# A change to a kernel

A Trainium2 kernel in Tile. Each change is traced through the code before it is run; then its result is given, and at the end why.

## The inputs

From the reference program:

~~~python
kernel_name = 'mk_sandwich_d1_jaxref_r4_adb6c4'
~~~

The reference program's inputs, by name, type and shape:

~~~text
L0_attn_hidden_states: float32 [4, 1024, 256]
L0_attn_attention_mask: float32 [4, 256]
L0_attn_rel_embeddings: float32 [128, 256]
L0_attn_Wq: float32 [256, 256]
L0_attn_bq: float32 [256]
L0_attn_Wk: float32 [256, 256]
L0_attn_bk: float32 [256]
L0_attn_Wv: float32 [256, 256]
L0_attn_bv: float32 [256]
L0_attn_Wo: float32 [256, 256]
L0_attn_bo: float32 [256]
L0_attn_ln_scale: float32 [256]
L0_attn_ln_bias: float32 [256]
L0_ffn_W1: float32 [8, 256, 1024]
L0_ffn_b1: float32 [8, 1024]
L0_ffn_W2: float32 [8, 1024, 256]
L0_ffn_b2: float32 [8, 256]
L0_ffn_Wr: float32 [256, 8]
L0_ffn_br: float32 [8]
~~~

## The kernel

This version passes the check below. Parts that the changes do not touch are left out, as marked.

~~~python
import math
from contextlib import ExitStack
import concourse.bass as bass
import concourse.tile as tile
from concourse import mybir
from concourse._compat import with_exitstack
F32 = mybir.dt.float32
AF = mybir.ActivationFunctionType
ALU = mybir.AluOpType
AX = mybir.AxisListType
PSUM = bass.MemoryType.PSUM
DRAM = bass.MemoryType.DRAM
P = 128
B, S, C = 4, 1024, 256
NH, D = 16, 16
HP = 32
NG = 4
GH = 4
NT = S // P
NTOK = B * S
SPAN = 64
E, FF = 8, 1024
NFC = FF // P
KC = C // P
W = 512
WIN = 3 * P
TW = 255
TC, TP = P, P
HI, LO = 55, 455
QB = 4
NQ = NT // QB
KM = 21
VW = 24
TB = P
NF = -(-((B - 1) * S - E * (TB - 1)) // TB)
NB = (NTOK + E * (TB - 1)) // TB
SLOTS = E * NTOK + NTOK
I32 = mybir.dt.int32
SCALE = 1.0 / math.sqrt(D * 3)
# ... lines 40 to 47 left out
):
# ... lines 49 to 51 left out
    const = ctx.enter_context(tc.tile_pool(name="const", bufs=1))
    small = ctx.enter_context(tc.tile_pool(name="small", bufs=4))
    ident = const.tile([P, P], F32, name="ident")
    nc.sync.dma_start(out=ident, in_=ident_d)
    half = const.tile([P, NT], F32, name="half")
    nc.gpsimd.memset(half, -0.5)
    hbm = ctx.enter_context(tc.tile_pool(name="hbm", bufs=1, space=DRAM))
    x1h = hbm.tile([NTOK + P, C], F32, name="x1h")
    x1a = hbm.tile([NTOK - S, C], F32, name="x1a")
    lists = hbm.tile([SLOTS, 1], I32, name="lists")
    b1h = hbm.tile([E, P, NFC], F32, name="b1h")
    dh = hbm.tile([E, C], F32, name="dh")
    rt = ctx.enter_context(tc.tile_pool(name="rt", bufs=1))
    def stats(agg, src):
        st = small.tile([P, 6], F32, name="st")
        nc.vector.bn_stats(out=st, in_=src)
        nc.vector.bn_aggr(out=agg, in_=st)
    def rsqrt(agg, n, eps):
        ve = small.tile([P, NT], F32, name="ve")
        rs = small.tile([P, NT], F32, name="rs")
        nc.vector.tensor_scalar(ve[:, :n], agg[:, :n, 1], eps, None, ALU.add)
        nc.gpsimd.tensor_tensor(rs[:, :n], ve[:, :n], half[:, :n], ALU.pow)
        return rs
    def normalize(dst, src, agg, rs, i):
        nc.vector.tensor_scalar(dst, src, agg[:, i, 0:1], rs[:, i : i + 1], ALU.subtract, ALU.mult)
    with ExitStack() as ax:
        wts = ax.enter_context(tc.tile_pool(name="wts", bufs=1))
        wq = wts.tile([P, KC, NG * P], F32, name="wq")
        wk = wts.tile([P, KC, NG * P], F32, name="wk")
        wv = wts.tile([P, KC, C], F32, name="wv")
        wo = wts.tile([P, KC, C], F32, name="wo")
        tab = wts.tile([P, NG, 2, TW + 1], F32, name="tab")
        bias = wts.tile([P, NG, 3], F32, name="bias")
        keep = wts.tile([P, 2], F32, name="keep")
        obb = wts.tile([P, 4, C], F32, name="obb")
        mask = wts.tile([P, 2, P], F32, name="mask")
        m4 = wts.tile([P, QB, P], F32, name="m4")
        p_u = ax.enter_context(tc.tile_pool(name="p_u", bufs=7, space=PSUM))
        p_v = ax.enter_context(tc.tile_pool(name="p_v", bufs=1, space=PSUM))
        xin = ax.enter_context(tc.tile_pool(name="xin", bufs=3))
        xts = ax.enter_context(tc.tile_pool(name="xts", bufs=1))
        dram = ax.enter_context(tc.tile_pool(name="dram", bufs=1, space=DRAM))
        xrh = dram.tile([NTOK, C], F32, name="xrh")
        shifts = [[dram.tile([P, GH, W], F32, name=f"shift{n}{m}") for m in range(2)] for n in range(3)]
        def unit():
            return p_u.tile([P, 512], F32, name="u")
        xT = {}
        begun = {}
        def load(b, t, pool=xin):
            xt = begun[b, t] = pool.tile([P, 2, C], F32, name="xt")
            nc.sync.dma_start(out=xt, in_=x_t[b][:, t : t + 2, :])
        def prep(b, t):
            xt = begun[b, t]
            agg = small.tile([P, NT, 2], F32, name="agg")
            for n in range(2):
                stats(agg[:, n, :], xt[:, n, :])
            begun[b, t] = xt, agg, rsqrt(agg, 2, 1e-5)
        def prep1(b, t):
            xt, agg, rs = begun[b, t]
            for n in range(2):
                normalize(xt[:, n, :], xt[:, n, :], agg, rs, n)
            begun[b, t] = xt
        def prep2(b, t):
            xt = begun.pop((b, t))
            if t == 0:
                xT[b] = xts.tile([P, KC, S], F32, name="xT")
# ... lines 118 to 127 left out
        wr = rt.tile([P, KC, E], F32, name="wr")
        brb = rt.tile([P, E], F32, name="brb")
        iota = rt.tile([P, E], F32, name="iota")
        ebase = rt.tile([P, E], F32, name="ebase")
        ones_m = rt.tile([P, P], F32, name="ones_m")
        before = rt.tile([P, P], F32, name="before")
        ids = rt.tile([P, B * NT], I32, name="ids")
        count = rt.tile([P, E], F32, name="count")
        rb = rt.tile([P, E * NFC], F32, name="rb")
        drow = rt.tile([E, C], F32, name="drow")
        dsum = rt.tile([P, C], F32, name="dsum")
        four = rt.tile([P, E], F32, name="four")
        num_e = rt.tile([P, E], F32, name="num_e")
        steps = rt.tile([P, B * NT], F32, name="steps")
        behind_t = rt.tile([P, B * NT], F32, name="behind_t")
        ahead_t = rt.tile([P, B * NT], F32, name="ahead_t")
        def route_setup(sp):
# ... lines 145 to 168 left out
            pad = sp.tile([P, SLOTS // P], I32, name="pad")
            nc.gpsimd.memset(pad, NTOK)
            nc.sync.dma_start(out=lists.rearrange("(p n) o -> p (n o)", p=P), in_=pad)
        def clear(sp):
            zero = sp.tile([P, GH, W - TW - P], F32, name="zero")
            nc.gpsimd.memset(zero, 0.0)
            for pair in shifts:
                for dt, c0 in zip(pair, (TC, TP)):
                    nc.sync.dma_start(out=dt[:, :, :c0], in_=zero[:, :, :c0])
                    nc.sync.dma_start(out=dt[:, :, c0 + TW :], in_=zero[:, :, : W - TW - c0])
            nc.sync.dma_start(out=x1h[NTOK:, :], in_=zero[:, :2, :P])
        def others_setup(sp):
            b1r = sp.tile([E * NFC, P], F32, name="b1r")
            nc.sync.dma_start(out=b1r, in_=b1_d.rearrange("e (f p) -> (e f) p", p=P))
            b2r = sp.tile([E, C], F32, name="b2r")
# ... lines 184 to 186 left out
            b1c = sp.tile([P, E * NFC], F32, name="b1c")
# ... lines 188 to 193 left out
        with tc.tile_pool(name="setup", bufs=1) as sp:
            relr = sp.tile([P, C], F32, name="relr")
            nc.sync.dma_start(out=relr, in_=rel_d)
            raw = sp.tile([P, 2, KC, C], F32, name="raw")
            nc.sync.dma_start(out=raw[:, 1], in_=wk_d.rearrange("(k p) c -> p k c", p=P))
            brow = sp.tile([1, 2, C], F32, name="brow")
            for n, d in enumerate((bq_d, bk_d)):
                nc.sync.dma_start(out=brow[:, n, :], in_=d.rearrange("(o c) -> o c", o=1))
            hot = sp.tile([P, 2, W], F32, name="hot")
            nc.sync.dma_start(out=hot[:, 0, :], in_=hotc_d)
            nc.sync.dma_start(out=hot[:, 1, :], in_=hotp_d)
            gmask = sp.tile([P, NG], F32, name="gmask")
            nc.sync.dma_start(out=gmask, in_=gmask_d)
            nc.sync.dma_start(out=raw[:, 0], in_=wq_d.rearrange("(k p) c -> p k c", p=P))
            for t in range(0, NT, 2):
                load(0, t, sp if t == 6 else xin)
            for n, d in enumerate((bo_d, lns_d, lnb_d, bv_d)):
                nc.sync.dma_start(out=obb[:, n, :], in_=d.partition_broadcast(P))
# ... lines 212 to 221 left out
            bpad = sp.tile([1, 2, NH, HP], F32, name="bpad")
# ... lines 223 to 226 left out
            bcol = sp.tile([P, 2, NG], F32, name="bcol")
# ... lines 228 to 235 left out
            row = sp.tile([P, 5], F32, name="row")
# ... lines 237 to 240 left out
            relT = sp.tile([P, KC, P], F32, name="relT")
# ... lines 242 to 245 left out
            posk = sp.tile([P, NG * P], F32, name="posk")
# ... lines 247 to 251 left out
            far = sp.tile([P, 2, NG, 2], F32, name="far")
            mix = sp.tile([P, 2, NG, P], F32, name="mix")
# ... lines 254 to 275 left out
            for n, w in enumerate((wq, wk)):
                for g in range(NG):
# ... lines 278 to 280 left out
                    wT = turned[n, g] = sp.tile([P, KC, P], F32, name="wT", bufs=2 * NG)
# ... lines 282 to 316 left out
        ctp = ax.enter_context(tc.tile_pool(name="ctp", bufs=1))
        two = ax.enter_context(tc.tile_pool(name="two", bufs=3))
        stg = ax.enter_context(tc.tile_pool(name="stg", bufs=1))
        blk_p = ax.enter_context(tc.tile_pool(name="blk", bufs=4))
        inner = ax.enter_context(ExitStack())
        qkp = inner.enter_context(tc.tile_pool(name="qkp", bufs=2))
        vp = inner.enter_context(tc.tile_pool(name="vp", bufs=NG + 1))
        ring = inner.enter_context(tc.tile_pool(name="ring", bufs=4))
        ptp = inner.enter_context(tc.tile_pool(name="ptp", bufs=2))
        pv = p_v.tile([P, 512], F32, name="pv")
        nc.vector.memset(pv, 0.0)
        proj = {}
        def project(n, what, t):
            b, g = divmod(n, NG)
            gs, ts = slice(g * P, (g + 1) * P), slice(t, t + 512)
            if (n, what) not in proj:
                for m in ("q",) if what == "q" else ("k", "k_hi"):
                    proj[n, m] = qkp.tile([P, S - 2 * P if m == "k_hi" else S], F32, name=m)
            w = wq if what == "q" else wk
            pm = unit()
            for kc in range(KC):
                nc.tensor.matmul(pm, lhsT=w[:, kc, gs], rhs=xT[b][:, kc, ts], start=(kc == 0), stop=(kc == KC - 1))
            if what == "q":
                nc.scalar.activation(proj[n, "q"][:, ts], pm, AF.Identity, bias=bias[:, g, 0:1], scale=SCALE)
            else:
                tl = min(t + 512, S - 2 * P)
                nc.scalar.activation(
# ... lines 344 to 347 left out
        def values(b, t):
            if t == 0:
                vals[b] = []
                for g in range(NG):
                    v = vp.tile([P, NT, GH, VW], F32, name="v")
                    nc.gpsimd.memset(v[:, :, :, D:], 0.0)
                    nc.gpsimd.memset(v[:, :, :, D : D + 1], 1.0)
                    vals[b].append(v)
            pm = unit()
            for j in range(2):
# ... lines 358 to 370 left out
        def tables(u):
# ... lines 372 to 382 left out
            st = stg.tile([P, GH, 2, TW + 1], F32, name="stage")
            for h in range(GH):
                nc.scalar.copy(st[:, h].rearrange("p m w -> p (m w)"), us[h][:, : 2 * (TW + 1)])
            en = small.tile([P, 2, GH], F32, name="ends")
# ... lines 387 to 390 left out
        def skewed(u, m):
            dt = shifts[u % 3][m]
            near[u, m] = nr = ring.tile([P, GH, WIN], F32, name=("qpos", "kpos")[m], bufs=(2, 4)[m])
            skew = bass.AP(tensor=dt.tensor, offset=dt.offset + P - 1, ap=[[GH * W - 1, P], [W, GH], [1, WIN]])
            nc.sync.dma_start(out=nr, in_=skew)
        def mend(u, m):
            if u % NT != (0, NT - 1)[m]:
                for h in range(GH):
                    w = near[u, m][:, h, (0, 2 * P)[m] : (P, 3 * P)[m]]
                    nc.vector.scalar_tensor_tensor(w, mask[:, m, :], ends[u][:, m, h : h + 1], w, ALU.mult, ALU.add)
        kept, most = {}, {}
        def runs(i):
# ... lines 403 to 405 left out
            if x0 + 4 > NT:
                xs.insert(0, (NT - 4, x0, True))
            else:
                xs.insert(0, (z, x0 + 4, False))
            lo, hi = min(x0, NT - 4), x0 + 4
            ys = []
            if lo > 0:
                ys.append((0, lo, True))
            if hi < NT:
                ys.append((hi, NT, False))
            return xs, ys
        banks = {}
        def turn_x(u):
            n, i = divmod(u, NT)
            a, z = max(i - 1, 0), min(i + 2, NT)
            us = banks["x", u] = [unit() for _ in range(GH)]
            for h in range(GH):
                for c in range(a, z):
                    at = (i - c + 1) * P
                    nc.tensor.matmul(
                        us[h][:, (c - a) * P : (c - a + 1) * P], lhsT=near[u - i + c, 1][:, h, at : at + P], rhs=ident,
                        start=(c == a), stop=False, is_transpose=True,
                    )
        def first_x(u):
# ... lines 430 to 432 left out
            xs, _ = runs(i)
            us = banks.pop(("x", u))
            for c0, c1, small_k in xs:
                for h in range(GH):
                    r = h * HP
                    at = 0 if c0 == a else nw
                    nc.tensor.matmul(
                        us[h][:, at : at + (c1 - c0) * P], lhsT=proj[n, "q"][r : r + HP, i * P : (i + 1) * P],
                        rhs=proj[n, "k_hi" if small_k else "k"][r : r + HP, c0 * P : c1 * P],
                        start=False, stop=(c0 == a),
                    )
            kept[u] = ring.tile([P, GH, WIN], F32, name="kept", bufs=5)
            most[u] = small.tile([P, GH, 3], F32, name="mx")
            banks["n", u] = us
        def near_x(u, h0, h1):
            n, i = divmod(u, NT)
            a, z = max(i - 1, 0), min(i + 2, NT)
            nw, w0 = (z - a) * P, (a - i + 1) * P
            us, sn, mx = banks["n", u], kept[u], most[u]
            for h in range(h0, h1):
                nc.vector.tensor_tensor_reduce(
                    out=sn[:, h, w0 : w0 + nw], in0=us[h][:, :nw], in1=near[u, 0][:, h, w0 : w0 + nw],
                    scale=1.0, scalar=-3.0e38, op0=ALU.add, op1=ALU.max, accum_out=mx[:, h, 0:1],
                )
                nc.vector.tensor_reduce(mx[:, h, 1:2], us[h][:, nw:], AX.X, ALU.max)
        def first_y(u):
            n, i = divmod(u, NT)
            a, z = max(i - 1, 0), min(i + 2, NT)
            nw, w0 = (z - a) * P, (a - i + 1) * P
            _, ys = runs(i)
            us = [unit() for _ in range(GH)]
            at = 0
            for c0, c1, small_k in ys:
                for h in range(GH):
                    r = h * HP
                    nc.tensor.matmul(
                        us[h][:, at : at + (c1 - c0) * P], lhsT=proj[n, "q"][r : r + HP, i * P : (i + 1) * P],
                        rhs=proj[n, "k_hi" if small_k else "k"][r : r + HP, c0 * P : c1 * P], start=True, stop=True,
                    )
                at += (c1 - c0) * P
            mx = most.pop(u)
            for h in range(GH):
                nc.vector.tensor_reduce(mx[:, h, 2:3], us[h], AX.X, ALU.max)
            nc.vector.tensor_reduce(m4[:, i % QB, KM - 1 :: HP], mx, AX.X, ALU.max, negate=True)
            for h in range(GH):
                w = kept[u][:, h, w0 : w0 + nw]
                j = h * HP + KM - 1
                nc.gpsimd.tensor_scalar(w, w, m4[:, i % QB, j : j + 1], 1.0, ALU.add, ALU.mult)
        def maxima(blk):
            pm = unit()
            for t in range(QB):
                nc.tensor.transpose(pm[:, t * P : (t + 1) * P], m4[:, t, :], ident)
            return pm
        def add_maxima(blk, pm):
            n, qb = divmod(blk, NQ)
            w = proj[n, "q"][:, qb * 512 : (qb + 1) * 512]
            nc.vector.tensor_tensor(w, w, pm, ALU.add)
        def turn_near(blk, c):
            n, qb = divmod(blk, NQ)
            t0 = qb * QB
            us = banks["s", blk, c] = [unit() for _ in range(GH)]
            a, z = max(c - 1, t0), min(c + 2, t0 + QB)
            for h in range(GH):
                for t in range(a, z):
                    at = (c - t + 1) * P
                    nc.tensor.matmul(
                        us[h][:, (t - t0) * P : (t - t0 + 1) * P], lhsT=kept[n * NT + t][:, h, at : at + P], rhs=ident,
                        start=(t == a), stop=False, is_transpose=True,
                    )
        def second(blk, c):
            n, qb = divmod(blk, NQ)
            t0 = qb * QB
            us = banks.pop(("s", blk, c))
            a, z = max(c - 1, t0), min(c + 2, t0 + QB)
            todo = []
            if a >= z:
                todo.append((t0, t0 + QB, t0 > c))
            else:
                if a > t0:
                    todo.append((t0, a, False))
                if z < t0 + QB:
                    todo.append((z, t0 + QB, True))
            for f0, f1, small_k in todo:
                for h in range(GH):
                    r = h * HP
                    nc.tensor.matmul(
                        us[h][:, (f0 - t0) * P : (f1 - t0) * P],
                        lhsT=proj[n, "k_hi" if small_k else "k"][r : r + HP, c * P : (c + 1) * P],
                        rhs=proj[n, "q"][r : r + HP, f0 * P : f1 * P], start=(a >= z), stop=True,
                    )
            pt = ptp.tile([P, GH, 512], F32, name="pt")
            for h in range(GH):
                nc.scalar.activation(pt[:, h, :], us[h], AF.Exp)
            return pt
        ctxs = {}
        def attend(blk, c, pt, first, last):
            n, qb = divmod(blk, NQ)
            b, g = divmod(n, NG)
            for h in range(GH):
                nc.tensor.matmul(
                    pv[h * HP : h * HP + VW, :], lhsT=vals[b][g][:, c, h, :], rhs=pt[:, h, :], start=first, stop=last
                )
            if not last:
                return
            sv = two.tile([P, 512], F32, name="sv")
            nc.scalar.copy(sv, pv)
            tails.append((blk, sv))
        tails = []
        def divide(blk, sv):
            n, qb = divmod(blk, NQ)
            b, g = divmod(n, NG)
            if b not in ctxs:
                ctxs[b] = ctp.tile([P, NT, C], F32, name="ctx")
            pm = unit()
            for t in range(QB):
                nc.tensor.transpose(pm[:, t * P : (t + 1) * P], sv[:, t * P : (t + 1) * P], ident)
            pw = pm.rearrange("p (t h e) -> p t h e", t=QB, e=HP)
            rc = small.tile([P, QB, GH], F32, name="rc")
            nc.vector.reciprocal(rc, pw[:, :, :, D])
            for t in range(QB):
                nc.vector.tensor_tensor(
                    ctxs[b][:, qb * QB + t, g * GH * D : (g + 1) * GH * D].rearrange("p (h e) -> p h e", e=D),
                    pw[:, t, :, :D], rc[:, t, :].unsqueeze(2).to_broadcast([P, GH, D]), ALU.mult,
                )
            if g == NG - 1:
                finish(b, qb)
        def others(e):
            w2 = []
            for n in range(2):
                w2.append(ctp.tile([P, NFC // 2, C], F32, name="w2", tag="o", bufs=2))
                nc.sync.dma_start(
                    out=w2[n], in_=w2_d[e, n * FF // 2 : (n + 1) * FF // 2].rearrange("(f p) c -> p f c", p=P)
                )
            lift = small.tile([P, NFC, HP], F32, name="lift", bufs=2)
            nc.vector.memset(lift, 0.0)
            nc.vector.tensor_copy(lift[:, :, :E], rb[:, e * NFC : (e + 1) * NFC].unsqueeze(2).to_broadcast([P, NFC, E]))
            nc.vector.memset(lift[:, :, e : e + 1], 0.0)
            begun[e] = w2, lift
        def others2(e):
            w2, lift = begun.pop(e)
            pm = unit()
            for f in range(NFC):
                r = f % 4 * HP
                nc.tensor.matmul(
                    pm[r : r + HP, :C], lhsT=lift[:, f, :], rhs=w2[f // 4][:, f % 4, :], start=(f < 4), stop=(f >= 4)
                )
            nc.vector.tensor_tensor(dsum, dsum, pm[:, :C], ALU.add)
            if e == E - 1:
                pm = unit()
                nc.tensor.matmul(pm[:E, :C], lhsT=four, rhs=dsum, start=True, stop=True)
                nc.vector.tensor_tensor(drow, drow, pm[:E, :C], ALU.add)
                nc.sync.dma_start(out=dh, in_=drow)
        queue = []
        def finish(b, hf):
            HT = NT // 2
            t_0 = hf * HT
            ctx_, o = ctxs[b], ctp.tile([P, HT, C], F32, name="o", bufs=2)
            agg = [small.tile([P, HT, 2], F32, name=f"agg{n}", bufs=2) for n in range(3)]
            rs, keep_ = {}, {}
            def turn(t):
                pm = unit()
                for n in range(2):
                    for k in range(KC):
                        at = (n * KC + k) * P
                        nc.tensor.transpose(pm[:, at : at + P], ctx_[:, t_0 + t + n, k * P : (k + 1) * P], ident)
                cT = two.tile([P, 512], F32, name="cT", tag="sv")
                nc.scalar.copy(cT, pm)
                xr = xin.tile([P, 2, C], F32, name="xr", tag="xt")
                r0 = (b * NT + t_0 + t) * P
                nc.sync.dma_start(out=xr, in_=xrh[r0 : r0 + 2 * P, :].rearrange("(t p) c -> p t c", p=P))
                keep_[t] = cT, xr
            def out_proj(t):
                cT, xr = keep_.pop(t)
                pm = unit()
                for n in range(2):
                    for k in range(KC):
                        nc.tensor.matmul(
                            pm[:, n * C : (n + 1) * C], lhsT=cT[:, (n * KC + k) * P : (n * KC + k + 1) * P],
                            rhs=wo[:, k, :], start=(k == 0), stop=(k == KC - 1),
                        )
                nc.vector.tensor_tensor(o[:, t : t + 2, :], pm.rearrange("p (t c) -> p t c", t=2), xr, ALU.add)
                for n in range(2):
                    stats(agg[0][:, t + n, :], o[:, t + n, :])
                if t == HT - 2:
                    rs[0] = rsqrt(agg[0], HT, 1e-7)
            def scale(t):
                for n in range(t, t + 2):
                    w = o[:, n, :]
                    nc.vector.scalar_tensor_tensor(w, w, agg[0][:, n, 0:1], obb[:, 1, :], ALU.subtract, ALU.mult)
                    nc.vector.scalar_tensor_tensor(w, w, rs[0][:, n : n + 1], obb[:, 2, :], ALU.mult, ALU.add)
            def scaled(t):
                for n in range(2):
                    stats(agg[1][:, t + n, :], o[:, t + n, :])
                if t == HT - 2:
                    rs[1] = rsqrt(agg[1], HT, 1e-5)
                xt = xin.tile([P, 2, C], F32, name="xt")
                nc.sync.dma_start(out=xt, in_=x_t[b][:, t_0 + t : t_0 + t + 2, :])
                keep_[t] = xt
            def residual(t):
                xt = keep_.pop(t)
                for n in range(2):
                    normalize(o[:, t + n, :], o[:, t + n, :], agg[1], rs[1], t + n)
                nc.gpsimd.tensor_tensor(o[:, t : t + 2, :], o[:, t : t + 2, :], xt, ALU.add)
                r0 = (b * NT + t_0 + t) * P
                for d in (x1h, x1a) if b < B - 1 else (x1h,):
                    nc.sync.dma_start(out=d[r0 : r0 + 2 * P, :].rearrange("(t p) c -> p t c", p=P), in_=o[:, t : t + 2, :])
            def again(t):
                for n in range(2):
                    stats(agg[2][:, t + n, :], o[:, t + n, :])
                if t == HT - 2:
                    rs[2] = rsqrt(agg[2], HT, 1e-5)
            lg = small.tile([P, HT, E], F32, name="lg", bufs=2)
            def logits0(t):
                xn = keep_[t] = two.tile([P, 2, C], F32, name="xn", tag="sv")
                for n in range(2):
                    normalize(xn[:, n, :], o[:, t + n, :], agg[2], rs[2], t + n)
            def logits(t):
                xn = keep_.pop(t)
                pm = unit()
                for n in range(2):
                    for k in range(KC):
                        at = (n * KC + k) * P
                        nc.tensor.transpose(pm[:, at : at + P], xn[:, n, k * P : (k + 1) * P], ident)
                x2 = two.tile([P, 512], F32, name="x2", tag="sv")
                nc.scalar.copy(x2, pm)
                keep_[t] = x2
            def logits2(t):
                x2 = keep_.pop(t)
                pl = unit()
                for n in range(2):
                    for k in range(KC):
                        at = (n * KC + k) * P
                        nc.tensor.matmul(
                            pl[:, n * E : (n + 1) * E], lhsT=x2[:, at : at + P], rhs=wr[:, k, :],
                            start=(k == 0), stop=(k == KC - 1),
                        )
                nc.vector.tensor_tensor(
                    lg[:, t : t + 2, :], pl[:, : 2 * E].rearrange("p (t e) -> p t e", t=2),
                    brb.unsqueeze(1).to_broadcast([P, 2, E]), ALU.add,
                )
            acc = small.tile([P, HT, E], F32, name="acc", bufs=2)
            def choose():
                mx = small.tile([P, HT], F32, name="big")
                nc.vector.tensor_reduce(mx, lg, AX.X, ALU.max)
                io = iota.unsqueeze(1).to_broadcast([P, HT, E])
                nc.vector.tensor_tensor(lg, lg, mx.unsqueeze(2).to_broadcast([P, HT, E]), ALU.is_equal)
                nc.vector.tensor_tensor(lg, lg, io, ALU.mult)
                ix = small.tile([P, HT], F32, name="ix")
                nc.vector.tensor_reduce(ix, lg, AX.X, ALU.min)
                nc.vector.tensor_tensor(lg, io, ix.unsqueeze(2).to_broadcast([P, HT, E]), ALU.is_equal)
                for t in range(HT):
                    nc.vector.tensor_copy(acc[:, t, :], count)
                    nc.vector.tensor_tensor(count, count, lg[:, t, :], ALU.add)
            def place():
                pm = unit()
                pk = pm[:, : HT * E]
                nc.tensor.matmul(pk, lhsT=before, rhs=lg.rearrange("p n e -> p (n e)"), start=True, stop=False)
                nc.tensor.matmul(pk, lhsT=ones_m, rhs=acc.rearrange("p n e -> p (n e)"), start=False, stop=True)
                nc.vector.tensor_tensor(
                    acc, pk.rearrange("p (n e) -> p n e", e=E), ebase.unsqueeze(1).to_broadcast([P, HT, E]), ALU.add
                )
                nc.vector.tensor_tensor(acc, acc, lg, ALU.mult)
                sl = small.tile([P, HT], F32, name="sl")
                nc.vector.tensor_reduce(sl, acc, AX.X, ALU.add)
                si = small.tile([P, HT], I32, name="si")
                nc.vector.tensor_copy(si, sl)
                keep_["si"] = si
            def scatter(t):
                nc.gpsimd.indirect_dma_start(
                    out=lists[:, :], out_offset=bass.IndirectOffsetOnAxis(ap=keep_["si"][:, t : t + 1], axis=0),
                    in_=ids[:, b * NT + t_0 + t : b * NT + t_0 + t + 1], in_offset=None,
                )
            pairs = range(0, HT, 2)
            for t in pairs:
                queue.append((turn, t))
                if t:
                    queue.append((out_proj, t - 2))
            queue.append((out_proj, HT - 2))
            for f in (scale, scaled, residual, again):
                for t in pairs:
                    queue.append((f, t))
            for t in pairs:
                queue.append((logits0, t))
                if t:
                    queue.append((logits2, t - 2))
                queue.append((logits, t))
            queue.append((logits2, HT - 2))
            queue.append((choose,))
            queue.append((place,))
            part = b - (B - 2) if hf and b >= B - 2 else None
            plan = [] if part is None else [(need, part), (spread, part), (slots, part)]
            for t in range(HT):
                queue.append((scatter, t))
                if plan:
                    queue.append(plan.pop(0))
            if part == 0:
                for j in range(NF):
                    queue.append((begin, j))
        NBS = (NF, NB - NF)
        sized, found = {}, {}
        def need(part):
            pm = unit()
            nc.tensor.matmul(pm[:, :E], lhsT=ones_m, rhs=count, start=True, stop=True)
            num = blk_p.tile([P, E], F32, name="num")
            nc.vector.tensor_copy(num, pm[:, :E])
            n = (B - 1) * NT if part == 0 else B * NT
            bound = ahead_t if part == 0 else behind_t
            over = blk_p.tile([P, E, B * NT], F32, name="over", bufs=1)
            nc.vector.tensor_tensor(
                over[:, :, :n], num.unsqueeze(2).to_broadcast([P, E, n]), bound[:, :n].unsqueeze(1).to_broadcast([P, E, n]),
                ALU.is_ge if part == 0 else ALU.is_gt,
            )
            each = blk_p.tile([P, E], F32, name="each")
            nc.vector.tensor_reduce(each, over[:, :, :n], AX.X, ALU.add)
            sized[part] = each
        def spread(part):
            each = sized[part]
            done = None
            if part:
                done = sized["done"]
                nc.vector.tensor_tensor(each, each, done, ALU.subtract)
            cum = blk_p.tile([P, E + 1], F32, name="cum")
            nc.vector.memset(cum, 0.0)
            for e in range(E):
                nc.vector.tensor_tensor(cum[:, e + 1 : e + 2], cum[:, e : e + 1], each[:, e : e + 1], ALU.add)
            if part == 0:
                nc.vector.tensor_scalar(cum, cum, float(NF), None, ALU.min)
                done = sized["done"] = blk_p.tile([P, E], F32, name="done", bufs=1)
                nc.vector.tensor_tensor(done, cum[:, 1:], cum[:, :E], ALU.subtract)
            base = blk_p.tile([P, E], F32, name="base")
            nc.vector.tensor_scalar(base, cum[:, :E], -float(TB), -float(E * NTOK), ALU.mult, ALU.add)
            nc.vector.tensor_tensor(base, base, ebase, ALU.add)
            if part:
                step = blk_p.tile([P, E], F32, name="step")
                nc.vector.tensor_scalar(step, done, float(TB), None, ALU.mult)
                nc.vector.tensor_tensor(base, base, step, ALU.add)
            sized[part] = cum, base
        def slots(part):
            cum, base = sized[part]
            n = NBS[part]
            hot = blk_p.tile([P, n, E + 1], F32, name="hot", bufs=1)
            nc.vector.tensor_tensor(
                hot, cum.unsqueeze(1).to_broadcast([P, n, E + 1]), steps[:, :n].unsqueeze(2).to_broadcast([P, n, E + 1]), ALU.is_le
            )
            one = blk_p.tile([P, n, E], F32, name="one", bufs=1)
            nc.vector.tensor_tensor(one, hot[:, :, :E], hot[:, :, 1:], ALU.subtract)
            at = hot[:, :, :E]
            nc.vector.tensor_tensor(
                at, base.unsqueeze(1).to_broadcast([P, n, E]), behind_t[:, :n].unsqueeze(2).to_broadcast([P, n, E]), ALU.add
            )
            nc.vector.tensor_tensor(at, at, one, ALU.mult)
            nc.vector.tensor_tensor(one, one, num_e.unsqueeze(1).to_broadcast([P, n, E]), ALU.mult)
            both = blk_p.tile([P, 2, n], F32, name="both", bufs=2)
            nc.vector.tensor_reduce(both[:, 0, :], at, AX.X, ALU.add)
            nc.vector.tensor_scalar(both[:, 0, :], both[:, 0, :], float(E * NTOK), None, ALU.add)
            nc.vector.tensor_reduce(both[:, 1, :], one, AX.X, ALU.add)
            res = blk_p.tile([P, 2, n], I32, name="res", bufs=2)
            nc.vector.tensor_copy(res, both)
            found[part] = both, res
        live = {}
        def begin(i):
            part, j = (0, i) if i < NF else (1, i - NF)
            both, res = found[part]
            at = nc.sync.value_load(res[0:1, 0, j : j + 1], min_val=0, max_val=E * NTOK)
            it = blk_p.tile([P, 1], I32, name="it", bufs=NF + 4)
            nc.sync.dma_start(out=it, in_=lists[bass.ds(at, TB), :])
            live[i] = {"it": it, "e": res[0:1, 1, j : j + 1]}
        def weights(i):
            v = live[i]
            e = bass.ds(nc.sync.value_load(v["e"], min_val=0, max_val=E - 1), 1)
            b1s = v["b1s"] = blk_p.tile([P, NFC], F32, name="b1s", bufs=6)
            nc.sync.dma_start(out=b1s, in_=b1h[e].rearrange("o p f -> (o p) f"))
            dr = v["dr"] = e_p[0].tile([P, C], F32, name="dr", bufs=4)
            nc.sync.dma_start(out=dr, in_=dh[e].to_broadcast([P, C]))
            w1 = v["w1"] = w_p[0].tile([P, KC, FF], F32, name="w1")
            nc.sync.dma_start(out=w1, in_=w1_d[e].rearrange("o (k p) f -> p (o k) f", p=P))
            w2 = v["w2"] = w_p[0].tile([P, NFC, C], F32, name="w2")
            nc.sync.dma_start(out=w2, in_=w2_d[e].rearrange("o (f p) c -> p (o f) c", p=P))
        def gather(i):
            v = live[i]
            x = v["x"] = e_p[0].tile([P, C], F32, name="x", bufs=7)
            nc.gpsimd.indirect_dma_start(
                out=x, out_offset=None, in_=x1a[:, :] if i < NF else x1h[:, :],
                in_offset=bass.IndirectOffsetOnAxis(ap=v["it"][:, 0:1], axis=0),
            )
        def measure(i):
            v = live[i]
            agg = small.tile([P, NT, 2], F32, name="agg")
            stats(agg[:, 0, :], v["x"])
            v["agg"] = agg, rsqrt(agg, 1, 1e-5)
        def center(i):
            v = live[i]
            xn = v["xn"] = e_p[0].tile([P, C], F32, name="xn", bufs=2)
            normalize(xn, v["x"], *v["agg"], 0)
        def turn_in(i):
            v = live[i]
            pm = unit()
            for k in range(KC):
                nc.tensor.transpose(pm[:, k * P : (k + 1) * P], v["xn"][:, k * P : (k + 1) * P], ident)
            x2T = v["x2T"] = e_p[0].tile([P, KC, TB], F32, name="x2T", bufs=2)
            nc.scalar.copy(x2T.rearrange("p k t -> p (k t)"), pm[:, :C])
        def layer1(i):
            v = live[i]
            h = v["h"] = e_p[0].tile([P, NFC, TB], F32, name="h", bufs=2)
            for f0 in range(0, NFC, 4):
                ph = unit()
                for j in range(4):
                    f = f0 + j
                    for kc in range(KC):
                        nc.tensor.matmul(
                            ph[:, j * TB : (j + 1) * TB], lhsT=v["w1"][:, kc, f * P : (f + 1) * P], rhs=v["x2T"][:, kc, :],
                            start=(kc == 0), stop=(kc == KC - 1),
                        )
                for j in range(4):
                    f = f0 + j
                    hp, b = ph[:, j * TB : (j + 1) * TB], v["b1s"][:, f : f + 1]
                    if j % 2 == 0:
                        nc.scalar.activation(h[:, f, :], hp, AF.Relu, bias=b)
                    else:
                        nc.vector.tensor_scalar(h[:, f, :], hp, b, 0.0, ALU.add, ALU.max)
        def layer2(i):
            v = live[i]
            py = unit()[:, :C]
            for f in range(NFC):
                nc.tensor.matmul(py, lhsT=v["h"][:, f, :], rhs=v["w2"][:, f, :], start=(f == 0), stop=(f == NFC - 1))
            agg = small.tile([P, NT, 2], F32, name="agg")
            ys = v["ys"] = e_p[0].tile([P, C], F32, name="ys", bufs=3)
            nc.vector.tensor_tensor(ys, py, v["dr"], ALU.add)
            stats(agg[:, 0, :], ys)
            v["agg"] = agg, rsqrt(agg, 1, 1e-5)
        def close(i):
            v = live.pop(i)
            y = e_p[0].tile([P, C], F32, name="y", bufs=4)
            normalize(y, v["ys"], *v["agg"], 0)
            nc.vector.tensor_tensor(y, y, v["x"], ALU.add)
            nc.gpsimd.indirect_dma_start(
                out=out_r, out_offset=bass.IndirectOffsetOnAxis(ap=v["it"][:, 0:1], axis=0),
                in_=y, in_offset=None, bounds_check=NTOK - 1, oob_is_err=False,
            )
        NU = B * NG * NT
        ORDER = {0: list(range(NT)), 1: [(3 + c) % NT for c in range(NT)]}
        pend = []
        def where(blk, m):
            return blk, ORDER[blk % NQ][m]
        def keys(blk, m):
            c = ORDER[blk % NQ][m]
            pend.append((blk, c, second(blk, c), m == 0, m == NT - 1))
        def sums(keep):
            if len(pend) > keep:
                attend(*pend.pop(0))
        def extras(u):
            n, i = divmod(u, NT)
            b, g = divmod(n, NG)
            if u >= NU:
                return
            if u % 3 == 1 and u // 3 < E:
                others(u // 3)
            if u % 3 == 0 and 1 <= u // 3 <= E:
                others2(u // 3 - 1)
            if g == 0 and i < 4 and b:
                values(b, 2 * i)
            if n + 1 < NU // NT:
                if i == 4:
                    project(n + 1, "q", 0)
                    project(n + 1, "k", 0)
                elif i == 5:
                    project(n + 1, "k", 512)
                elif i == 6:
                    project(n + 1, "q", 512)
                if g == NG - 1 and b + 1 < B and 1 <= i < 5:
                    prep2(b + 1, 2 * i - 2)
        def ahead(u, f, lag):
            n, i = divmod(u, NT)
            b, g = divmod(n, NG)
            if u < NU and g == NG - 1 and b + 1 < B and 0 <= i - lag < 4:
                f(b + 1, 2 * (i - lag))
        for what in ("q", "k"):
            for t in (0, 512):
                project(0, what, t)
        for u in range(3):
            tables(u)
            skewed(u, 1)
            if u < 2:
                skewed(u, 0)
            values(0, 2 * u)
        values(0, 6)
        for u, m in ((0, 1), (1, 1), (0, 0)):
            mend(u, m)
        def slot():
            if queue:
                f, *args = queue.pop(0)
                f(*args)
        for u in range(NU + QB):
            blk, s = u // QB - 1, u % QB
            one = u < NU
            two_ = blk >= 0
            if s == 0:
                slot()
                ahead(u, load, 0)
                if one:
                    turn_x(u)
                if one:
                    first_x(u)
                if two_:
                    pm = maxima(blk)
                if one:
                    near_x(u, 0, 2)
                if two_:
                    add_maxima(blk, pm)
                if one:
                    near_x(u, 2, GH)
                sums(0)
                if two_:
                    turn_near(*where(blk, 2 * s))
                if tails:
                    divide(*tails.pop(0))
                if two_:
                    keys(blk, 2 * s)
                if u + 2 < NU:
                    mend(u + 2, 1)
                ahead(u, prep, 0)
                slot()
                if u + 3 < NU:
                    tables(u + 3)
                    skewed(u + 3, 1)
                if 0 < u + 2 < NU:
                    skewed(u + 2, 0)
                sums(0)
                slot()
                if two_:
                    turn_near(*where(blk, 2 * s + 1))
                if two_:
                    keys(blk, 2 * s + 1)
                if not one:
                    slot()
                    slot()
                if u + 1 < NU:
                    mend(u + 1, 0)
                ahead(u, prep1, 1)
                if one:
                    first_y(u)
                extras(u)
            else:
                ahead(u, load, 0)
                if two_:
                    turn_near(*where(blk, 2 * s))
                if two_:
                    keys(blk, 2 * s)
                slot()
                if one:
                    turn_x(u)
                if one:
                    first_x(u)
                if one:
                    near_x(u, 0, GH)
                slot()
                if u + 2 < NU:
                    mend(u + 2, 1)
                sums(0)
                if u + 3 < NU:
                    tables(u + 3)
                    skewed(u + 3, 1)
                if 0 < u + 2 < NU:
                    skewed(u + 2, 0)
                if u + 1 < NU:
                    mend(u + 1, 0)
                if tails:
                    divide(*tails.pop(0))
                sums(0)
                if two_:
                    turn_near(*where(blk, 2 * s + 1))
                ahead(u, prep1, 1)
                if two_:
                    keys(blk, 2 * s + 1)
                if one:
                    first_y(u)
                slot()
                if not one:
                    slot()
                    slot()
                ahead(u, prep, 0)
                extras(u)
        while pend:
            sums(0)
        divide(*tails.pop(0))
        inner.close()
        w_p = [ax.enter_context(tc.tile_pool(name="w_p", bufs=3))]
        e_p = [ax.enter_context(tc.tile_pool(name="e_p", bufs=2))]
        started = []
        def start(i):
            for j in range(len(started), min(i + 1, NB)):
                if j >= NF:
                    if queue:
                        break
                    begin(j)
                gather(j)
                started.append(j)
        start(3)
        for i in range(2):
            weights(i)
        for i in range(2):
            measure(i)
        center(0)
        turn_in(0)
        for i in range(NB):
            if i + 1 < NB:
                center(i + 1)
            layer1(i)
            if i:
                close(i - 1)
            slot()
            if i + 2 < NB:
                while len(started) <= i + 2:
                    slot()
                    start(i + 4)
                weights(i + 2)
            if i + 1 < NB:
                turn_in(i + 1)
            slot()
            if i + 2 < NB:
                measure(i + 2)
            start(i + 4)
            layer2(i)
            slot()
            slot()
        close(NB - 1)
_INS = [
    "L0_attn_hidden_states", "L0_attn_rel_embeddings", "L0_attn_Wq", "L0_attn_bq", "L0_attn_Wk", "L0_attn_bk",
    "L0_attn_Wv", "L0_attn_bv", "L0_attn_Wo", "L0_attn_bo", "L0_attn_ln_scale", "L0_attn_ln_bias",
    "L0_ffn_W1", "L0_ffn_b1", "L0_ffn_W2", "L0_ffn_b2", "L0_ffn_Wr", "L0_ffn_br",
]
def _bucket(r):
    a = abs(r)
    if a <= 32:
        return 31 if a < 32 else 32
    n = math.ceil(round(math.log(a / 32) / math.log(127 / 32) * 31, 9)) + 32
    return n if r > 0 else -n
def _constants():
    import numpy as np
    clip = lambda n: min(max(n, 0), 2 * SPAN - 1)
    hotc = np.zeros((P, W), np.float32)
    hotp = np.zeros((P, W), np.float32)
    for s in range(W):
        hotc[clip(_bucket(255 - s) + SPAN), s] = 1.0
        hotp[clip(-_bucket(255 - s) + SPAN), s] = 1.0
    gmask = np.zeros((P, NG), np.float32)
    sel = np.zeros((P, P), np.float32)
    for g in range(4):
        gmask[g * HP : g * HP + D, g] = 1.0
        sel[g * HP + D, g * HP : (g + 1) * HP] = 1.0
    esel = np.zeros((E, E, P), np.float32)
    for e in range(E):
        esel[e, e, :] = 1.0
    iota = np.tile(np.arange(E, dtype=np.float32) - E, (P, 1))
    return {"ident": np.eye(P, dtype=np.float32), "hotc": hotc, "hotp": hotp, "gmask": gmask,
            "sel": sel, "esel": esel, "iota": iota}
def kernel(**inputs):
    import numpy as np
    import concourse.bacc as bacc
    from concourse.bass_utils import run_bass_kernel_spmd
    nc = bacc.Bacc("TRN2", target_bir_lowering=False, num_devices=1)
    given = {name: np.ascontiguousarray(inputs[name]) for name in _INS}
    given.update(_constants())
    arrays, args = {}, []
    for name, a in given.items():
        arrays[f"in_{name}_dram"] = a
        args.append(nc.dram_tensor(f"in_{name}_dram", a.shape, mybir.dt.from_np(a.dtype), kind="ExternalInput").ap())
    out = nc.dram_tensor("out_dram", (B, S, C), F32, kind="ExternalOutput").ap()
    with tile.TileContext(nc) as tc:
        tile_layer(tc, *args, out)
    r = run_bass_kernel_spmd(nc, [arrays], core_ids=[0])
    return r.results[0]["out_dram"]
~~~

## The check

Each version is built for the chip and then run in the instruction-level simulator with its race detector on. The run must end, and the outputs must be finite and agree with the reference within bounds. A version can fail by a data race, a semaphore race, a deadlock, NaN or inf, wrong values, a read of memory that it has not written, or a refusal by the build. The simulator fills memory that was never written with NaN and refuses most reads of bytes that still belong to an earlier tile. Tile gives a tile its slot at its first write; tiles of one tag take their slots in the order in which the code first writes them, while other ready work may be reordered; a deadlock over slots is found when the kernel is built.

## Change 1, to the kernel above

~~~diff
--- before.py
+++ after.py
@@ -582,7 +582,7 @@
                 nc.tensor.matmul(pm[:E, :C], lhsT=four, rhs=dsum, start=True, stop=True)
                 nc.vector.tensor_tensor(drow, drow, pm[:E, :C], ALU.add)
                 nc.sync.dma_start(out=dh, in_=drow)
-        queue = []
+        queue, late = [], []
         def finish(b, hf):
             HT = NT // 2
             t_0 = hf * HT
@@ -722,9 +722,8 @@
             part = b - (B - 2) if hf and b >= B - 2 else None
             plan = [] if part is None else [(need, part), (spread, part), (slots, part)]
             for t in range(HT):
-                queue.append((scatter, t))
-                if plan:
-                    queue.append(plan.pop(0))
+                queue.append((late.append, (scatter, t)))
+            queue.extend(plan)
             if part == 0:
                 for j in range(NF):
                     queue.append((begin, j))
@@ -919,8 +918,12 @@
         for u, m in ((0, 1), (1, 1), (0, 0)):
             mend(u, m)
         def slot():
-            if queue:
+            if queue and not (late and queue[0][0] is begin):
                 f, *args = queue.pop(0)
+                f(*args)
+        def one_late():
+            if late:
+                f, *args = late.pop(0)
                 f(*args)
         for u in range(NU + QB):
             blk, s = u // QB - 1, u % QB
@@ -971,6 +974,7 @@
                 ahead(u, prep1, 1)
                 if one:
                     first_y(u)
+                one_late()
                 extras(u)
             else:
                 ahead(u, load, 0)
@@ -1011,6 +1015,7 @@
                     slot()
                     slot()
                 ahead(u, prep, 0)
+                one_late()
                 extras(u)
         while pend:
             sums(0)
@@ -1022,7 +1027,7 @@
         def start(i):
             for j in range(len(started), min(i + 1, NB)):
                 if j >= NF:
-                    if queue:
+                    if queue or late:
                         break
                     begin(j)
                 gather(j)
@@ -1044,6 +1049,8 @@
             if i + 2 < NB:
                 while len(started) <= i + 2:
                     slot()
+                    if not queue:
+                        one_late()
                     start(i + 4)
                 weights(i + 2)
             if i + 1 < NB:
@@ -1055,6 +1062,7 @@
             layer2(i)
             slot()
             slot()
+            one_late()
         close(NB - 1)
 _INS = [
     "L0_attn_hidden_states", "L0_attn_rel_embeddings", "L0_attn_Wq", "L0_attn_bq", "L0_attn_Wk", "L0_attn_bk",
~~~

### Trace

1. The hunks, in order.
 - `queue, late = [], []`: a second Python list, no device memory.
 - `finish`: each `(scatter, t)` entry becomes `(late.append, (scatter, t))`. The plan (`need`, `spread`, `slots`) follows as a block instead of being interleaved with the scatters.
 - `slot()`: refuses to pop while `late` is nonempty and the head is `begin`. `one_late()` is new and pops one scatter.
 - Both branches of the `u` loop: `one_late()` before `extras(u)`.
 - `start`: breaks for `j >= NF` on `queue or late`.
 - Tail `while`: `if not queue: one_late()`. Tail body: `one_late()` after the last two slots.
 Device objects touched: `lists` (DRAM), tile `si` (pool `small`, 4 buffers), `ids`. The moved accesses are the scatters; the reader to watch is `begin`'s read of `lists`.

2. Python mechanics. `slot` does `f, *args = queue.pop(0)`, so `f` is `late.append` and `args` is `[(scatter, t)]`. The call puts one tuple in `late`. `one_late` unpacks it to `scatter` with `t`, and `scatter(t)` is called. `t` is stored as a value. `b`, `t_0` and `keep_` belong to that call of `finish`, so a later `finish` cannot rebind them. `begin` is a single function object, defined before the `u` loop, so `queue[0][0] is begin` compares properly; `late.append` is never `begin`. `queue.extend(plan)` with an empty plan adds nothing.

3. Constants. NT = 8, HT = 4, pairs 0 and 2. NF = ceil((3072 - 1016)/128) = ceil(16.06) = 17. NB = 5112 // 128 = 39. NU = 128, and the loop runs u = 0 to 131. Entries per `finish`: turn and out_proj 4; scale, scaled, residual, again 8; logits0, logits, logits2 6; choose, place 2; late appends 4. That is 24. For b = 2, hf = 1 add 3 plan entries and 17 begins: 44. For b = 3, hf = 1: 27.

4. Can `begin` read `lists` before the scatters of its tokens have been written into the program? The last attention block of b = 2 half 0 is blk 22, with keys in u = 92 to 95. Its final attend is a `sums(0)` in u = 96, so `divide` and `finish(2, 0)` fall at u = 96. `finish(2, 1)` falls at u = 100. The queue is empty beforehand: b = 1's 48 entries enter at u = 64 and 68, and drain at three per u.
 Slots: two after the divide in u = 96, then three per u, so 2 + 3k entries are done by the end of u = 96 + k. Entries 45 to 48 are the four late appends of half 1. Entries 45 to 47 run in u = 111 and 48 in u = 112. `one_late` ends each u: t = 0 in u = 111, t = 1 in 112, t = 2 in 113, t = 3 in 114. Entries 49 to 51 (plan) run in u = 112 and 113. Entry 52 is the first `begin`, and the guard holds it while `late` has members, through the slots of u = 114. The begins run from u = 115.
 Half 0's four scatters entered `late` as entries 21 to 24 around u = 103, and were gone by u = 107. So every scatter of b <= 2 precedes every `begin` of part 0 in program order. `lists` is a tile of the DRAM pool, so the tracked read-after-write on it carries the wait for the DMA. This is the wait the Trainium skill's DMA page asks for: two DMAs are not ordered by their queue, only by the completion semaphore.

5. Do the begins end before the tail needs them? 17 begins at three per u from u = 115 end in u = 120. `finish(3, 0)` arrives at u = 128. `start(3)` then calls `gather(0)` to `gather(3)`, and `live[0..16]` all exist. No KeyError.

6. Could the guard make the build spin? The tail `while len(started) <= i + 2` would loop without progress only if `queue` held `begin` at its head while `late` was nonempty, because `one_late` there needs an empty queue. By step 5 no `begin` entry is left in the tail, since part 1 appends none. The guarded state occurs only in the `u` loop, where `one_late` is unconditional. The spin is unreachable.

7. Tail trips. After the divide at u = 128 there are 4 slots in that u and 5 in each of 129 to 131, 19 in all. Of the 24 entries, place and four late appends remain. The final `divide` adds 27, making 32. Each i runs four slots.
 - i = 0: place and three appends, then one scatter.
 - i = 1: the fourth append. Half 0's scatters end at i = 3.
 - Half 1's place is entry 25 (i = 6). Its appends are 26 to 29 (i = 6 and 7), the plan 30 to 32 (i = 7).
 - Its scatters run at the ends of i = 6 to 9.
 After i = 9 both lists are empty. `start(i + 4)` first asks for j = 17 at i = 13, when `queue or late` is false, so the break is not taken and `found[1]` exists from i = 7. The `while` condition at i = 13 is 17 <= 15, false. At i = 36, `i + 2` is 38, and the last block has already been started. Every scatter is emitted before `begin(17)`.

8. Would a part 1 block be read with a list entry missing? All 32 scatter groups are in the program by i = 9, before i = 13. Part 0's blocks are full ones over b < 3, and no b = 3 scatter is needed for them. The pad fill of `lists` sits in `route_setup`, left out in part, but its printed DMA is in setup, before any queue exists.

9. Lifetime of `si`. Each `finish` writes one `si`, and its four readers now come later. Could a later `place` need the slot first? Successive places are at least 24 entries apart: about 8 u in the main loop, and i = 0 against i = 6 in the tail. The four readers finish within about 4 u or 4 i of their appends. At most one or two of the 4 buffers are occupied, and the readers of each precede the write that would reuse it. No cycle, and no read of a reused slot.

10. Does moving the plan ahead of the scatters disturb data? `need` reads `count`, written by `choose`, earlier in the queue. `spread` and `slots` read `sized`, `steps`, `behind_t` and `ebase`. None reads `lists` or `si`. Next `count` writer: `choose` of `finish(3, 0)` at u >= 128, after `need(0)` near u = 112. Order of values is kept.

11. Other buffers. `it` has 21 buffers. 17 live begins at the tail's start match the former program, and j = 17 comes at i = 13, when blocks 0 to 12 are closed. `x` has 7 buffers; started blocks run to i + 4 after `close(i - 1)`, so five are live. These counts are unchanged, because the new break is never the one that decides. Pool queue: in the `u` loop `scatter` comes after `first_y`'s `gpsimd.tensor_scalar` on `kept`, with no shared bytes. Scatter destinations are distinct slots per token, and the operands are the same legal ones as before.

12. Weighing. No fault was met. The riskiest access is `begin`'s `lists[bass.ds(at, TB), :]` against the delayed scatters. It is closed by `if queue and not (late and queue[0][0] is begin)` for part 0 and by `if queue or late: break` for part 1. The remaining doubt is how the scheduler places the moved Pool DMAs, which the tracked dependencies cover. The forecast is a pass.

Verdict before the run: it passes the check (chance of passing: 93 in 100).

### Result

The version passed the check. It also gave the right result on a Trainium2 chip.

## Why change 1 passed

A near version deadlocked:

~~~text
DeadlockException: Deadlock detected!
Tile ctx_6464 (needed by I-6472, InstTensorTensor from kernel.py::553) is waiting for a slot of tag 'ctx' (without tag= or offset=, a tile's tag is its name) of pool 'ctp' (bufs=1); all of that tag's slots are held by ctx_1676.
Tile u_6562 (needed by I-6570, InstMatmult from kernel.py::498) is waiting for a slot of tag 'u' (without tag= or offset=, a tile's tag is its name) of pool 'p_u' (bufs=7); all of that tag's slots are held by u_6465, u_6543, u_6544, u_6545, u_6546, u_6560, u_6561.
If the tiles on a line above must be live at the same time, raise bufs= for their tag or give some of them another tag.
[cut]
~~~

From that version to this one:

~~~diff
--- before.py
+++ after.py
@@ -583,5 +583,5 @@
                 nc.vector.tensor_tensor(drow, drow, pm[:E, :C], ALU.add)
                 nc.sync.dma_start(out=dh, in_=drow)
-        queue = []
+        queue, late = [], []
         def finish(b, hf):
             HT = NT // 2
@@ -698,6 +698,4 @@
                 nc.vector.tensor_copy(si, sl)
                 keep_["si"] = si
-            def rest():
-                pass
             def scatter(t):
                 nc.gpsimd.indirect_dma_start(
@@ -725,7 +723,6 @@
             plan = [] if part is None else [(need, part), (spread, part), (slots, part)]
             for t in range(HT):
-                queue.append((scatter, t))
-                for _ in range(2 if b < B - 1 else 4):
-                    queue.append(plan.pop(0) if plan else (rest,))
+                queue.append((late.append, (scatter, t)))
+            queue.extend(plan)
             if part == 0:
                 for j in range(NF):
@@ -922,6 +919,10 @@
             mend(u, m)
         def slot():
-            if queue:
+            if queue and not (late and queue[0][0] is begin):
                 f, *args = queue.pop(0)
+                f(*args)
+        def one_late():
+            if late:
+                f, *args = late.pop(0)
                 f(*args)
         for u in range(NU + QB):
@@ -974,4 +975,5 @@
                 if one:
                     first_y(u)
+                one_late()
                 extras(u)
             else:
@@ -1014,4 +1016,5 @@
                     slot()
                 ahead(u, prep, 0)
+                one_late()
                 extras(u)
         while pend:
@@ -1025,5 +1028,5 @@
             for j in range(len(started), min(i + 1, NB)):
                 if j >= NF:
-                    if queue:
+                    if queue or late:
                         break
                     begin(j)
@@ -1047,4 +1050,6 @@
                 while len(started) <= i + 2:
                     slot()
+                    if not queue:
+                        one_late()
                     start(i + 4)
                 weights(i + 2)
@@ -1058,4 +1063,5 @@
             slot()
             slot()
+            one_late()
         close(NB - 1)
 _INS = [
~~~

The tightest place is `ctp`'s tag `ctx`, which has one buffer. The first `divide` of the next batch writes a new `ctx`. That tile gets its slot only after `turn`, queued by `finish(b, 1)`, has read the old one. For b = 0, `finish` runs at u = 32 and 36, and the next `ctx` is first written at u = 40.

Here `queue.append((late.append, (scatter, t)))` keeps each `finish` at 24 entries before any plan or `begin` entries. The slots pop 24 entries before that `divide`, so both turns, entries 25 and 26, are issued in u = 40 after it, one before and one after `tables(u + 3)`.

For b < B - 1 the near version put two `rest` or plan entries behind each scatter, making 32 per `finish` before any `begin` entries. The turns became entries 33 and 34, popped in u = 43. Its message shows the result: `ctx_6464` waits for `ctx_1676`, and `u_6465`, likely that `divide`'s `pm`, holds one of seven `u` slots. `u_6562`, at what is likely `turn_near`'s matmul, can get none. The late turns need a `u` slot too, so they never free `ctx_1676`. What holds the other six `u` tiles is not pinned; `tables` is partly left out.

`one_late()` spaces the scatters outside the queue, so they cost no extra slots. The deciding rule, that a slot waits for its holder's readers, comes from the message and the stated slot rule.

The trace in hindsight. The forecast was right. Steps 4 and 7 decided it: every scatter of b <= 2 precedes every `begin` of part 0, and every scatter precedes `begin(17)`. Recounted, 24, 44 and 27 entries, the begins in u = 115 to 120, and j = 17 at i = 13 all hold. The gap is an omission. Step 3 counted 24 entries per `finish` but never set that against `ctx` with one buffer or `u` with seven, the risk the near version met. Step 8 leaned partly on left-out `route_setup`. The result settles step 12's doubt about the moved Pool DMAs for the built schedule, and the chip run gave the right result too.

To carry over. When a change adds, removes or spaces entries in a work queue drained at a fixed rate, count when the last reader of each single-buffer tile is issued against the next tile's first write. Count also the PSUM slots taken in between.
